# A change to a kernel

A Trainium2 kernel in Tile. Each change is traced through the code before it is run; then its result is given, and at the end why.

## The inputs

From the reference program:

~~~python
kernel_name = 'mk_sandwich_d1_jaxref_r8_cf1b76'
~~~

The reference program's inputs, by name, type and shape:

~~~text
L0_attn_x: float32 [16, 256, 256]
L0_attn_W_Q: float32 [16, 256, 128]
L0_attn_W_K: float32 [16, 256, 128]
L0_attn_W_V: float32 [16, 256, 128]
L0_attn_W_O: float32 [16, 128, 256]
L0_attn_b_Q: float32 [16, 128]
L0_attn_b_K: float32 [16, 128]
L0_attn_b_V: float32 [16, 128]
L0_attn_b_O: float32 [256]
L0_ffn_gate_W_packed: int32 [2048, 128]
L0_ffn_gate_scales: float32 [2048, 8]
L0_ffn_up_W_packed: int32 [2048, 128]
L0_ffn_up_scales: float32 [2048, 8]
L0_ffn_down_W_packed: int32 [256, 1024]
L0_ffn_down_scales: float32 [256, 64]
~~~

## The kernel

This version passes the check below.

~~~python
import math
from collections import deque
from contextlib import ExitStack
import concourse.bass as bass
import concourse.tile as tile
from concourse import mybir
from concourse._compat import with_exitstack
from concourse.masks import make_identity
F32 = mybir.dt.float32
F32R = mybir.dt.float32r
I32 = mybir.dt.int32
AF = mybir.ActivationFunctionType
ALU = mybir.AluOpType
B, S, D, H, E, FF = 16, 256, 256, 16, 128, 2048
P = 128
NT = B * S
TB = 512
NBLK = NT // TB
NG = 8
BIG = 1.0e30
EPS = 1e-5
@with_exitstack
def kernel_body(
    ctx: ExitStack,
    tc: tile.TileContext,
    x: bass.AP,
    wq: bass.AP,
    wk: bass.AP,
    wv: bass.AP,
    wo: bass.AP,
    bq: bass.AP,
    bk: bass.AP,
    bv: bass.AP,
    bo: bass.AP,
    gp: bass.AP,
    gs: bass.AP,
    up: bass.AP,
    us: bass.AP,
    dp: bass.AP,
    ds: bass.AP,
    out: bass.AP,
):
    nc = tc.nc
    qscale = -1.0 / math.sqrt(E)
    const = ctx.enter_context(tc.tile_pool(name="const", bufs=1))
    wp = ctx.enter_context(tc.tile_pool(name="w", bufs=2))
    work = ctx.enter_context(tc.tile_pool(name="work", bufs=2))
    small = ctx.enter_context(tc.tile_pool(name="small", bufs=3))
    dram = ctx.enter_context(tc.tile_pool(name="dram", bufs=1, space=bass.MemoryType.DRAM))
    ps = ctx.enter_context(tc.tile_pool(name="ps", bufs=1, space=bass.MemoryType.PSUM))
    def f(ap):
        return ap.bitcast(F32)
    ident = const.tile([P, P], F32, name="ident")
    make_identity(nc, ident)
    mask = const.tile([P, 2 * P], F32, name="mask")
    nc.gpsimd.memset(mask, 0.0)
    nc.gpsimd.affine_select(
        out=mask[:, P:], in_=mask[:, P:], pattern=[[-1, P]],
        compare_op=ALU.is_ge, fill=BIG, base=0, channel_multiplier=1,
    )
    mhalf = const.tile([P, 4], F32, name="mhalf")
    nc.gpsimd.memset(mhalf, -0.5)
    bqk = const.tile([P, 3, H], F32, name="bqk")
    bqs = const.tile([P, H], F32, name="bqs")
    bob = const.tile([P, D], F32, name="bob")
    x1d = dram.tile([NT, D], F32, name="x1d")
    XT = {}
    ready = set()
    urgent, idle = deque(), deque()
    turn = [0]
    marks = {}
    lag = [0]
    def front(ins):
        marks.setdefault(ins.ins.engine, deque(maxlen=2)).append(ins.ins)
    def step(jobs):
        while jobs:
            with ExitStack() as behind:
                for m in marks.values():
                    behind.enter_context(tc.issue_after(m[lag[0]]))
                try:
                    next(jobs[0])
                    return
                except StopIteration:
                    jobs.popleft()
    def tick(every=2, often=1):
        turn[0] += 1
        for _ in range(often):
            step(urgent)
        if turn[0] % every == 0:
            step(idle)
    def finish(jobs):
        while jobs:
            step(jobs)
    def await_(found, key):
        while key not in found:
            step(urgent if urgent else idle)
    def half(t, b, hf):
        r = b * TB + hf * S
        return t[r : r + S, :].rearrange("(t p) d -> p t d", p=P)
    pow_ins = []
    def ln_stats(srcs):
        n = len(srcs)
        st = small.tile([P, 4, 6], F32, tag="st", name="st")
        mv = small.tile([P, 4, 2], F32, tag="mv", name="mv")
        rs = small.tile([P, 4], F32, tag="rs", name="rs")
        for t in range(n):
            nc.vector.bn_stats(st[:, t, :], srcs[t])
        for t in range(n):
            nc.vector.bn_aggr(mv[:, t, :], st[:, t, :])
        nc.vector.tensor_scalar(rs[:, :n], mv[:, :n, 1], EPS, None, ALU.add)
        pow_ins[:] = [nc.gpsimd.tensor_tensor(rs[:, :n], rs[:, :n], mhalf[:, :n], ALU.pow)]
        return mv, rs
    def pairs_of_h(ap, out):
        return ap.rearrange("p (two h) -> p two h" if out else "p (h two) -> p two h", two=2)
    def ln_apply(dst, src, mv, rs, t):
        return nc.vector.tensor_scalar(dst, src, mv[:, t, 0:1], rs[:, t : t + 1], ALU.subtract, ALU.mult)
    def ln_shift(mv, rs, n):
        nb = small.tile([P, 4], F32, tag="nb", name="nb")
        nc.vector.scalar_tensor_tensor(nb[:, :n], mv[:, :n, 0], -1.0, rs[:, :n], ALU.mult, ALU.mult)
        return nb
    def ln_apply_act(dst, src, nb, rs, t):
        nc.scalar.activation(dst, src, AF.Identity, bias=nb[:, t : t + 1], scale=rs[:, t : t + 1])
    def x_load(src, b, hf):
        xs = work.tile([P, 2, D], F32, tag="xs", name="xs", bufs=4)
        nc.sync.dma_start(xs, half(src, b, hf))
        return xs
    def wide(name):
        return work.tile([P, 4, D], F32, tag="wide", name=name, bufs=4)
    def spread(hop, tr):
        to = hop.rearrange("(k j) a n -> a j k n", k=4)
        for a in range(4):
            nc.sync.dma_start(to[a], tr[32 * a : 32 * (a + 1)])
    def turn_tokens(hop, xn):
        tr = wide("xtr").rearrange("p a b -> p (a b)").rearrange("p (k m i) -> p k m i", k=4, m=8)
        for kt in range(2):
            nc.vector.transpose(
                tr[:, :, 4 * kt : 4 * kt + 4, :].rearrange("p k t i -> p t k i"),
                xn[:, :, kt * P : (kt + 1) * P].rearrange("p t (k j) -> p t k j", k=4),
            )
            yield
        spread(hop, tr.rearrange("p k m i -> p k (m i)"))
        yield
    def split_tokens(key, hop):
        xr = wide("xr")
        nc.sync.dma_start(xr, hop)
        xr = xr.rearrange("p a (m i) -> p m a i", m=8)
        for _ in range(5):
            yield
        xt = work.tile([P, 2, 2, TB], F32R, tag="xT", name="xT", bufs=4)
        for kt in range(2):
            src = xr[:, 4 * kt : 4 * kt + 4]
            hi, lo = (xt[:, h, kt, :].rearrange("p (t a i) -> p t a i", t=4, a=4) for h in range(2))
            nc.scalar.copy(hi, src)
            yield
            nc.gpsimd.tensor_tensor(lo, src, f(hi), ALU.subtract)
            yield
        XT[key] = xt
        ready.add(key)
    def ln1(b):
        xs = [x_load(x, b, hf) for hf in range(2)]
        yield
        yield
        mv, rs = ln_stats([xs[hf][:, t, :] for hf in range(2) for t in range(2)])
        yield
        yield
        yield
        xn = wide("xn")
        for t in range(4):
            ln_apply(xn[:, t, :], xs[t // 2][:, t % 2, :], mv, rs, t)
            yield
        hop = dram.tile([P, 4, 2 * P], F32, tag="xhop", name="xhop", bufs=2)
        yield from turn_tokens(hop, xn)
        yield from split_tokens((1, b), hop)
    def to_xT(b, hf, xn, tag):
        tp = ps.tile([P, 2, S], F32, tag=tag, name="tpx")
        for kt in range(2):
            for t in range(2):
                nc.tensor.transpose(
                    tp[:, kt, t * P : (t + 1) * P], xn[:, t, kt * P : (kt + 1) * P], ident
                )
        if hf == 0:
            XT[1, b] = work.tile([P, 2, 2, TB], F32R, tag="xT", name="xT", bufs=4)
        cols = slice(hf * S, (hf + 1) * S)
        hi, lo = XT[1, b][:, 0, :, cols], XT[1, b][:, 1, :, cols]
        nc.scalar.copy(hi, tp)
        return nc.vector.tensor_tensor(lo, tp, f(hi), ALU.subtract)
    def ln1_now(b):
        xs = [x_load(x, b, hf) for hf in range(2)]
        yield
        mvrs = [ln_stats([xs[hf][:, t, :] for t in range(2)]) for hf in range(2)]
        front(pow_ins[0])
        xn = wide("xn")
        for hf in range(2):
            for t in range(2):
                front(ln_apply(xn[:, 2 * hf + t, :], xs[hf][:, t, :], *mvrs[hf], t))
        w_split(0, "k")
        for hf in range(2):
            front(to_xT(b, hf, xn[:, 2 * hf : 2 * hf + 2, :], ("pk", "pq")[hf]))
        ready.add((1, b))
    W = {}
    RAW = {}
    WD = {}
    def w_raw(g, n):
        src = {"q": wq, "k": wk, "v": wv, "o": wo}[n]
        raw = work.tile([P, 512], F32, tag="raw", name=f"raw{n}", bufs=5)
        nc.sync.dma_start(raw, src[g])
        RAW[g, n] = raw
    def w_tile(n):
        return wp.tile([P, 2, 512], F32R, tag=f"w{n}", name=f"w{n}", bufs=2)
    def w_split(p, n):
        raw = RAW.pop((p, n))
        w = w_tile(n)
        c = qscale if n == "q" else 1.0
        nc.scalar.activation(w[:, 0], raw, AF.Copy, scale=c)
        if n in "vo":
            nc.gpsimd.tensor_tensor(w[:, 1], raw, f(w[:, 0]), ALU.subtract)
        else:
            nc.vector.scalar_tensor_tensor(w[:, 1], raw, c, f(w[:, 0]), ALU.mult, ALU.subtract)
        WD[p, n] = dram.tile([P, 2, 512], F32, name=f"w{n}{p}")
        nc.sync.dma_start(WD[p, n], f(w))
        if p + 1 < NG:
            w_raw(p + 1, n)
        W[p, n] = w.rearrange("p s (k c) -> p s k c", k=2)
    def split(p, n):
        w_split(p, n)
        yield
    def w_get(p, n):
        if p < NG:
            urgent.append(split(p, n))
        elif p < len(pairs):
            w = w_tile(n)
            nc.sync.dma_start(f(w), WD[p % NG, n])
            W[p, n] = w.rearrange("p s (k c) -> p s k c", k=2)
    MOVING_LAST = ((0, 0), (1, 0), (0, 1))
    STATIONARY_LAST = ((0, 0), (0, 1), (1, 0))
    def mm3(o, terms, passes=STATIONARY_LAST, start=True, stop=True, shared=False):
        todo = [(lhs(a), rhs(c)) for lhs, rhs in terms for a, c in passes]
        for i, (lhs, rhs) in enumerate(todo):
            nc.tensor.matmul(
                o, lhs, rhs, start=start and i == 0, stop=stop and i == len(todo) - 1, skip_group_check=shared
            )
    units = [(b, g, j) for b in range(NBLK) for g in range(NG) for j in range(2)]
    N = len(units)
    pairs = [(b, g) for b in range(NBLK) for g in range(NG)]
    Q, K, V, PR, PT, PH, Z, PO = {}, {}, {}, {}, {}, {}, {}, {}
    def st_qk(i):
        b, g, j = units[i]
        h = 2 * g + j
        await_(ready, (1, b))
        await_(W, (i // 2, "k"))
        await_(W, (i // 2, "q"))
        xt = XT[1, b]
        wk_, wq_ = W[i // 2, "k"], W[i // 2, "q"]
        cols = slice(j * E, (j + 1) * E)
        pk = ps.tile([P, TB], F32, tag="pk", name="pk")
        mm3(pk, [(lambda a, kt=kt: wk_[:, a, kt, cols], lambda c, kt=kt: xt[:, c, kt, :]) for kt in range(2)], MOVING_LAST)
        kh = work.tile([P, TB], F32R, tag="kh", name="kh")
        kl = work.tile([P, TB], F32R, tag="kl", name="kl")
        kr = work.tile([P, 2, P], F32, tag="kr", name="kr")
        bias = bqk[:, 1, h : h + 1]
        nc.scalar.activation(kh, pk, AF.Identity, bias=bias)
        nc.scalar.activation(kr, pk.rearrange("p (a c) -> p a c", a=2)[:, :, 0:P], AF.Identity, bias=bias)
        nc.vector.scalar_tensor_tensor(kl, pk, bias, f(kh), ALU.add, ALU.subtract)
        K[i] = (kh, kl, kr)
        pq = ps.tile([P, TB], F32, tag="pq", name="pq")
        mm3(pq, [(lambda a, kt=kt: wq_[:, a, kt, cols], lambda c, kt=kt: xt[:, c, kt, :]) for kt in range(2)], MOVING_LAST)
        qh = work.tile([P, 2, P], F32R, tag="qh", name="qh")
        ql = work.tile([P, 2, P], F32R, tag="ql", name="ql")
        qr = work.tile([P, 2, P], F32, tag="qr", name="qr")
        bias = bqs[:, h : h + 1]
        pq2 = pq.rearrange("p (a c) -> p a c", a=2)
        nc.scalar.activation(qh, pq2[:, :, P:], AF.Identity, bias=bias)
        front(nc.scalar.activation(qr, pq2[:, :, 0:P], AF.Identity, bias=bias))
        front(nc.vector.scalar_tensor_tensor(ql, pq2[:, :, P:], bias, f(qh), ALU.add, ALU.subtract))
        Q[i] = (qh, ql, qr)
    def st_v(p, hf):
        await_(W, (p, "v"))
        xt, w = XT[1, pairs[p][0]], W[p, "v"]
        pv = ps.tile([P, 2, 2 * E], F32, tag="pv", name="pv")
        for bi in range(2):
            tok = slice(bi * S + hf * P, bi * S + hf * P + P)
            mm3(pv[:, bi, :], [(lambda a, kt=kt: xt[:, a, kt, tok], lambda c, kt=kt: w[:, c, kt, :]) for kt in range(2)])
        if hf == 0:
            vh = work.tile([P, 2, 2 * E], F32R, tag="vh", name="vh")
            vl = work.tile([P, 2, 2 * E], F32R, tag="vl", name="vl")
            front(nc.scalar.copy(vh, pv))
            front(nc.vector.tensor_tensor(vl, pv, f(vh), ALU.subtract))
            V[p] = [vh, vl, None]
        else:
            vr = work.tile([P, 2, 2 * E], F32, tag="vr", name="vr")
            front(nc.scalar.copy(vr, pv))
            V[p][2] = vr
    def st_s(u):
        qh, ql, qr = Q.pop(u)
        kh, kl, kr = K.pop(u)
        pr = work.tile([P, 3, 2, P], F32, tag="pr", name="pr")
        mn = small.tile([P, 2, 2], F32, tag="mn", name="mn")
        sm = small.tile([P, 2, 2], F32, tag="sm", name="sm")
        rc = small.tile([P, 2, 2], F32, tag="rc", name="rc")
        for bi in range(2):
            sc = ps.tile([P, 3 * P], F32, tag="sc", name="sc", bufs=2)
            ks = slice(bi * S, (bi + 1) * S)
            nc.tensor.matmul(sc[:, 0:P], qr[:, bi, :], kr[:, bi, :], start=True, stop=True)
            mm3(sc[:, P:], [(lambda a: (qh, ql)[a][:, bi, :], lambda c: (kh, kl)[c][:, ks])])
            for q, cs in ((0, slice(0, P)), (1, slice(P, 3 * P))):
                nc.vector.tensor_tensor_reduce(
                    sc[:, cs], sc[:, cs], mask[:, 2 * P - (cs.stop - cs.start) :], scale=1.0, scalar=3.0e38,
                    op0=ALU.add, op1=ALU.min, accum_out=mn[:, bi, q : q + 1],
                )
            scb = sc.rearrange("p (a c) -> p a c", a=3)
            parts = ((0, slice(0, 1)), (1, slice(1, 3)))
            for q, cs in parts:
                front(
                    nc.scalar.activation(
                        pr[:, cs, bi, :], scb[:, cs, :], AF.Exp, bias=mn[:, bi, q : q + 1], scale=-1.0,
                        accum_out=sm[:, bi, q : q + 1],
                    )
                )
            front(nc.vector.reciprocal(rc[:, bi, :], sm[:, bi, :]))
            for q, cs in parts:
                nc.gpsimd.tensor_scalar(
                    pr[:, cs, bi, :], pr[:, cs, bi, :], rc[:, bi, q : q + 1], 1.0, ALU.mult, ALU.mult
                )
        PR[u] = pr
    def st_t(u):
        pr = PR.pop(u)
        tr = work.tile([P, 4, 6, 32], F32, tag="tr", name="tr")
        front(
            nc.vector.transpose(
                tr.rearrange("p k m i -> p m k i"), pr.rearrange("p c b (k j) -> p (c b) k j", k=4)
            )
        )
        hop = dram.tile([P, 4, 6 * 32], F32, tag="hop", name="hop", bufs=3)
        spread(hop, tr.rearrange("p k m i -> p k (m i)"))
        pt = work.tile([P, 4, 6, 32], F32, tag="pt", name="pt")
        nc.sync.dma_start(pt.rearrange("p a m i -> p a (m i)"), hop)
        PT[u] = pt
    def st_p(u):
        pt = PT.pop(u).rearrange("p a m i -> p m a i")
        ph = work.tile([P, 2, 2, P], F32R, tag="ph", name="ph")
        pl = work.tile([P, 2, 2, P], F32R, tag="pl", name="pl")
        pd = work.tile([P, 2, P], F32, tag="pd", name="pd")
        four = [t.rearrange("p c b (a i) -> p (c b) a i", a=4) for t in (ph, pl)]
        front(nc.scalar.copy(four[0], pt[:, 0:4]))
        nc.gpsimd.tensor_tensor(four[1], pt[:, 0:4], f(four[0]), ALU.subtract)
        front(nc.scalar.copy(pd.rearrange("p b (a i) -> p b a i", a=4), pt[:, 4:6]))
        PH[u] = (ph, pl, pd)
    def st_z(u):
        b, g, j = units[u]
        ph, pl, pd = PH.pop(u)
        vh, vl, vr = V[u // 2]
        e = slice(j * E, (j + 1) * E)
        pz = ps.tile([P, TB], F32, tag="pz", name="pz")
        for bi in range(2):
            o = pz[:, bi * S : (bi + 1) * S]
            mm3(o, [(lambda a: (vh, vl)[a][:, bi, e], lambda c: (ph, pl)[c][:, :, bi, :])], MOVING_LAST, stop=False)
            nc.tensor.matmul(o[:, P:], vr[:, bi, e], pd[:, bi, :], start=False, stop=True)
        zh = work.tile([P, TB], F32R, tag="zh", name="zh", bufs=3)
        zl = work.tile([P, TB], F32R, tag="zl", name="zl", bufs=3)
        bias = bqk[:, 2, 2 * g + j : 2 * g + j + 1]
        front(nc.scalar.activation(zh, pz, AF.Identity, bias=bias))
        front(nc.vector.scalar_tensor_tensor(zl, pz, bias, f(zh), ALU.add, ALU.subtract))
        Z[u] = (zh, zl)
    def st_o(p, half):
        b, g = pairs[p]
        await_(W, (p, "o"))
        w = W[p, "o"]
        z = [Z[2 * p + j] for j in range(2)]
        if g == 0:
            PO[b, half] = ps.tile([P, 2, D], F32, tag=f"po{half}", name="po")
        po = PO[b, half]
        for t in range(2):
            tok = slice((2 * half + t) * P, (2 * half + t + 1) * P)
            mm3(
                po[:, t, :], [(lambda a, j=j: z[j][a][:, tok], lambda c, j=j: w[:, c, j, :]) for j in range(2)],
                start=g == 0 and t == 0, stop=g == NG - 1, shared=True,
            )
        if g == NG - 1:
            if half == 0:
                PO[b] = wide("att")
            a = PO[b][:, 2 * half : 2 * half + 2, :]
            front(nc.vector.tensor_tensor(a, po, bob.unsqueeze(1).to_broadcast([P, 2, D]), ALU.add))
            if half == 1:
                urgent.append(mid(b, PO.pop(b)))
    HOP2 = {}
    def mid(b, att):
        a = [att[:, t, :] for t in range(4)]
        xs = [x_load(x, b, hf) for hf in range(2)]
        xt = [xs[t // 2][:, t % 2, :] for t in range(4)]
        mv, rs = ln_stats(a)
        yield
        yield
        for t in range(4):
            ln_apply(a[t], a[t], mv, rs, t)
            yield
            if t % 2:
                hf = t // 2
                nc.gpsimd.tensor_tensor(xs[hf], xs[hf], att[:, 2 * hf : 2 * hf + 2, :], ALU.add)
                nc.sync.dma_start(half(x1d, b, hf), xs[hf])
                yield
        mv, rs = ln_stats(xt)
        yield
        yield
        xn = wide("xn")
        for t in range(4):
            ln_apply(pairs_of_h(xn[:, t, :], True), pairs_of_h(xt[t], False), mv, rs, t)
            yield
        HOP2[b] = dram.tile([P, 4, 2 * P], F32, name=f"xhop{b}")
        yield from turn_tokens(HOP2[b], xn)
        ready.add((0, b))
    FW = {}
    FD = {}
    FSRC = {"g": (gp, gs), "u": (up, us), "d": (dp, ds)}
    def f_tile(n):
        return wp.tile([P, 2, 2, 256], F32R, tag=f"f{n}", name=f"w{n}", bufs=2)
    def f_make(g, n):
        psrc, ssrc = FSRC[n]
        def temp(dtype, name):
            return work.tile([P, 2, 256], dtype, tag="raw", name=name, bufs=5)
        ld = temp(F32, "ld")
        pk, sc = ld[:, 0, :].bitcast(I32), ld[:, 1, :]
        nc.sync.dma_start(pk, psrc[g])
        nc.sync.dma_start(sc, ssrc[g].unsqueeze(1).to_broadcast([8, 16, 256]))
        yield
        yield
        c, sg, t, v = temp(I32, "codes"), temp(F32, "sg"), temp(F32, "t"), temp(F32, "v")
        nc.vector.tensor_scalar(c[:, 0, :], pk, 15, None, ALU.bitwise_and)
        nc.vector.tensor_scalar(c[:, 1, :], pk, 4, 15, ALU.arith_shift_right, ALU.bitwise_and)
        nc.vector.tensor_scalar(sg, c, 8.0, -2.0, ALU.is_ge, ALU.mult)
        yield
        nc.vector.tensor_scalar(c, c, 7, None, ALU.bitwise_and)
        nc.vector.tensor_scalar(t, c, 4.0, 0.5, ALU.max, ALU.mult)
        yield
        nc.vector.scalar_tensor_tensor(v, c, 0.5, t, ALU.mult, ALU.add)
        nc.vector.tensor_scalar(t, c, 6.0, 8.0, ALU.max, ALU.subtract)
        nc.gpsimd.tensor_tensor(v, v, t, ALU.add)
        yield
        yield
        nc.vector.scalar_tensor_tensor(v, sg, 1.0, v, ALU.add, ALU.mult)
        nc.gpsimd.tensor_tensor(v, v, sc.unsqueeze(1).to_broadcast([P, 2, 256]), ALU.mult)
        yield
        yield
        w = f_tile(n)
        nc.scalar.copy(w[:, 0], v)
        nc.gpsimd.tensor_tensor(w[:, 1], v, f(w[:, 0]), ALU.subtract)
        FD[g, n] = dram.tile([P, 2, 2, 256], F32, name=f"f{n}{g}")
        nc.sync.dma_start(FD[g, n], f(w))
        FW[0, g, n] = w
        yield
    def f_get(sb, g, n):
        if sb == 0:
            idle.append(f_make(g, n))
        elif sb < NBLK // 2:
            w = f_tile(n)
            nc.sync.dma_start(f(w), FD[g, n])
            FW[sb, g, n] = w
    I = {}
    def st_gu(q, c):
        sb, g, bb = parts[q]
        b = 2 * sb + bb
        await_(ready, (2, b))
        for n in "gu":
            await_(FW, (sb, g, n))
        xt = XT[2, b]
        wg, wu = FW[sb, g, "g"], FW[sb, g, "u"]
        cols = slice(c * P, (c + 1) * P)
        pg = ps.tile([P, TB], F32, tag=("pk", "pq")[c], name="pg")
        mm3(pg, [(lambda a, kt=kt: wg[:, a, kt, cols], lambda s, kt=kt: xt[:, s, kt, :]) for kt in range(2)], MOVING_LAST)
        pu = ps.tile([P, TB], F32, tag="sc", name="pu", bufs=2)
        mm3(pu, [(lambda a, kt=kt: wu[:, a, kt, cols], lambda s, kt=kt: xt[:, s, kt, :]) for kt in range(2)], MOVING_LAST)
        ge = work.tile([P, TB], F32, tag="kh", name="ge")
        nc.scalar.activation(ge, pg, AF.Gelu_apprx_tanh)
        it = work.tile([P, TB], F32, tag="kl", name="it")
        nc.vector.tensor_tensor(it, pu, ge, ALU.mult)
        th, tl, bufs = (("zh", "zl", 3), ("ph", "pl", 2))[c]
        ih = work.tile([P, TB], F32R, tag=th, name="ih", bufs=bufs)
        il = work.tile([P, TB], F32R, tag=tl, name="il", bufs=bufs)
        front(nc.scalar.copy(ih, it))
        front(nc.vector.tensor_tensor(il, it, f(ih), ALU.subtract))
        I[q, c] = (ih, il)
    ACC = {}
    X1 = {}
    def st_d(q, halves, cs=(0, 1)):
        sb, g, bb = parts[q]
        b = 2 * sb + bb
        await_(FW, (sb, g, "d"))
        w = FW[sb, g, "d"]
        i = [I[q, c] for c in range(2)]
        for c in cs if len(cs) == 1 else ((0, 1),):
            c = (c,) if isinstance(c, int) else c
            for half in halves:
                if g == 0 and 0 in c:
                    ACC[b, half] = ps.tile([P, 2, D], F32, tag=(("po0", "po1"), ("pv", "pz"))[bb][half], name="pd")
                po = ACC[b, half]
                for t in range(2):
                    n = 2 * half + t
                    tok = slice(n * P, (n + 1) * P)
                    mm3(
                        po[:, t, :], [(lambda a, k=k: i[k][a][:, tok], lambda s, k=k: w[:, s, k, :]) for k in c],
                        start=g == 0 and t == 0 and 0 in c, stop=g == NG - 1 and 1 in c, shared=True,
                    )
                if g == NG - 1 and 1 in c:
                    a = work.tile([P, 2, D], F32, tag="fa", name="fa")
                    front(nc.vector.tensor_copy(a, po))
                    urgent.append(end(b, half, a))
    def end(b, half, a):
        r = b * TB + half * S
        xs = X1[b][half]
        mv, rs = ln_stats([a[:, t, :] for t in range(2)])
        yield
        yield
        nb = ln_shift(mv, rs, 2)
        for t in range(2):
            ln_apply_act(a[:, t, :], a[:, t, :], nb, rs, t)
        (nc.vector if b == NBLK - 1 else nc.gpsimd).tensor_tensor(xs, xs, a, ALU.add)
        nc.sync.dma_start(out[r : r + S, :].rearrange("(t p) d -> p t d", p=P), xs)
        yield
    def scale_bias():
        nc.gpsimd.tensor_scalar(bqs, bqk[:, 0, :], qscale, 1.0, ALU.mult, ALU.mult)
        yield
    first = ln1_now(0)
    next(first)
    for n in "kqvo":
        w_raw(0, n)
    nc.sync.dma_start(bqk[:, 0, :], bq)
    nc.sync.dma_start(bqk[:, 1, :], bk)
    nc.sync.dma_start(bqk[:, 2, :], bv)
    nc.sync.dma_start(bob, bo.unsqueeze(0).to_broadcast([P, D]))
    warm = ps.tile([P, 4, P], F32, tag="pz", name="warm")
    for n in range(24):
        nc.tensor.transpose(warm[:, n % 4, :], ident, ident)
    urgent.append(first)
    finish(urgent)
    urgent.append(scale_bias())
    for n in "qv":
        urgent.append(split(0, n))
    finish(urgent)
    for n in "kq":
        w_get(1, n)
    w_get(0, "o")
    w_get(1, "v")
    for i in range(-3, N + 1):
        p = i // 2
        odd = i % 2 == 1
        if p >= 0:
            if not odd and p < len(pairs):
                b, g = pairs[p]
                if g == 1 and b + 1 < NBLK:
                    urgent.append(ln1(b + 1))
                if b == NBLK - 1 and 1 <= g < 4:
                    f_get(0, 0, "gud"[g - 1])
                if b == NBLK - 1 and 4 <= g < 6:
                    urgent.append(split_tokens((2, g - 4), HOP2[g - 4]))
                for n in "kqv":
                    w_get(p + 2, n)
            if odd:
                w_get(p + 1, "o")
        if 0 <= i + 2 < N:
            st_s(i + 2)
            tick()
        fills = [None, None]
        if not odd and p - 1 >= 0:
            fills = [lambda hf=hf: st_o(p - 1, hf) for hf in range(2)]
        if odd and 0 <= p + 1 < len(pairs):
            fills = [lambda hf=hf: st_v(p + 1, hf) for hf in range(2)]
        if fills[0]:
            fills[0]()
            tick()
        if 0 <= i < N:
            st_z(i)
            tick()
        if i + 3 < N:
            st_qk(i + 3)
            tick()
            tick()
        if fills[1]:
            fills[1]()
            tick()
        if 0 <= i + 2 < N:
            st_t(i + 2)
        if 0 <= i + 1 < N:
            st_p(i + 1)
            tick()
    parts = [(sb, g, bb) for sb in range(NBLK // 2) for g in range(NG) for bb in range(2)]
    lag[0] = -1
    for q in range(len(parts) + 1):
        stages = []
        if q < len(parts):
            sb, g, bb = parts[q]
            if bb == 0:
                if g + 1 < NG:
                    for n in "gud":
                        f_get(sb, g + 1, n)
                else:
                    for n in "gud":
                        f_get(sb + 1, 0, n)
            if g == 3 and sb + 1 < NBLK // 2:
                b = 2 * sb + 2 + bb
                await_(ready, (0, b))
                urgent.append(split_tokens((2, b), HOP2[b]))
            if g == NG - 2:
                b = 2 * sb + bb
                X1[b] = [x_load(x1d, b, hf) for hf in range(2)]
            stages.extend((st_gu, (q, c)) for c in range(2))
        if 0 < q < len(parts):
            stages.extend((st_d, (q - 1, (hf,))) for hf in range(2))
            stages = [stages[n] for n in (0, 2, 1, 3)]
        elif q > 0:
            stages.extend((st_d, (q - 1, (0, 1), (c,))) for c in range(2))
        for st, args in stages:
            st(*args)
            tick(1, 2 if q < 2 or q >= len(parts) - 2 else 1)
    finish(urgent)
_OUTS = [((NT, D), "float32")]
def kernel(**inputs):
    import numpy as np
    import concourse.bacc as bacc
    from concourse.bass_utils import run_bass_kernel_spmd
    a = {n.removeprefix("L0_"): np.asarray(v) for n, v in inputs.items()}
    def heads(w):
        return w.reshape(NG, 2, 2, P, E).transpose(0, 3, 2, 1, 4).reshape(NG, P, 512)
    def rows(w):
        return w.reshape(NG, P, 2, P).transpose(0, 3, 2, 1).reshape(NG, P, 256)
    def row_scales(s):
        return s.reshape(NG, P, 2, 8).transpose(0, 3, 2, 1).reshape(NG, 8, 256)
    laid = {
        "x": a["attn_x"].reshape(NT, D),
        "wq": heads(a["attn_W_Q"]),
        "wk": heads(a["attn_W_K"]),
        "wv": heads(a["attn_W_V"]),
        "wo": a["attn_W_O"].reshape(NG, 2, E, D).transpose(0, 2, 1, 3).reshape(NG, P, 512),
        "bq": a["attn_b_Q"].T,
        "bk": a["attn_b_K"].T,
        "bv": a["attn_b_V"].T,
        "bo": a["attn_b_O"],
        "gp": rows(a["ffn_gate_W_packed"]),
        "gs": row_scales(a["ffn_gate_scales"]),
        "up": rows(a["ffn_up_W_packed"]),
        "us": row_scales(a["ffn_up_scales"]),
        "dp": a["ffn_down_W_packed"].reshape(D, NG, P).transpose(1, 2, 0),
        "ds": a["ffn_down_scales"].reshape(D, NG, 8).transpose(1, 2, 0),
    }
    nc = bacc.Bacc("TRN2", target_bir_lowering=False, num_devices=1, dynamic_dma_scratch_size=1024)
    arrays, args = {}, []
    for name, v in laid.items():
        v = np.ascontiguousarray(v)
        arrays[f"in_{name}"] = v
        args.append(nc.dram_tensor(f"in_{name}", v.shape, mybir.dt.from_np(v.dtype), kind="ExternalInput").ap())
    for i, (shape, dtype) in enumerate(_OUTS):
        dt = mybir.dt.from_np(np.dtype(dtype))
        args.append(nc.dram_tensor(f"out_{i}", shape, dt, kind="ExternalOutput").ap())
    with tile.TileContext(nc) as tc:
        kernel_body(tc, *args)
    r = run_bass_kernel_spmd(nc, [arrays], core_ids=[0])
    return r.results[0]["out_0"].reshape(B, S, D)
~~~

## The check

Each version is built for the chip and then run in the instruction-level simulator with its race detector on. The run must end, and the outputs must be finite and agree with the reference within bounds. A version can fail by a data race, a semaphore race, a deadlock, NaN or inf, wrong values, a read of memory that it has not written, or a refusal by the build. The simulator fills memory that was never written with NaN and refuses most reads of bytes that still belong to an earlier tile. Tile gives a tile its slot at its first write; tiles of one tag take their slots in the order in which the code first writes them, while other ready work may be reordered; a deadlock over slots is found when the kernel is built. The race detector takes semaphore waits and drains, with what follows from them, as order. Queue order serves between TensorE's matmuls and transposes, except in the row-tile case below; on another engine it does not order a compute instruction's write after an earlier compute instruction's read, whatever the distance. It also counts as data races, when nothing orders them, two engines on one PSUM bank and 32-partition quadrant, reads included; two matmuls from different row tiles of one tiling mode into one bank and quadrant; and two Pool instructions in which different Q7 cores both read or both write the same 16 partitions, the cores being counted from each operand's start partition. A wait on an engine's compute instruction covers its earlier compute instructions. Most reads of SBUF or PSUM bytes last written under another tensor's name are refused, padding included.

## Change 1, to the kernel above

~~~diff
--- before.py
+++ after.py
@@ -66,6 +66,13 @@
     x1d = dram.tile([NT, D], F32, name="x1d")
     XT = {}
     ready = set()
+    queue = [None]
+    def dma(dst, src):
+        if queue[0] is None:
+            queue[0] = nc.sync.dma_start(dst, src).ins
+            return
+        with tc.issue_after(queue[0]):
+            queue[0] = nc.sync.dma_start(dst, src).ins
     urgent, idle = deque(), deque()
     turn = [0]
     marks = {}
@@ -82,8 +89,14 @@
                     return
                 except StopIteration:
                     jobs.popleft()
+    late = deque()
+    def overdue(now):
+        while late and late[0][0] <= now:
+            _, do, args = late.popleft()
+            do(*args)
     def tick(every=2, often=1):
         turn[0] += 1
+        overdue(turn[0])
         for _ in range(often):
             step(urgent)
         if turn[0] % every == 0:
@@ -122,14 +135,14 @@
         nc.scalar.activation(dst, src, AF.Identity, bias=nb[:, t : t + 1], scale=rs[:, t : t + 1])
     def x_load(src, b, hf):
         xs = work.tile([P, 2, D], F32, tag="xs", name="xs", bufs=4)
-        nc.sync.dma_start(xs, half(src, b, hf))
+        dma(xs, half(src, b, hf))
         return xs
     def wide(name):
         return work.tile([P, 4, D], F32, tag="wide", name=name, bufs=4)
     def spread(hop, tr):
         to = hop.rearrange("(k j) a n -> a j k n", k=4)
         for a in range(4):
-            nc.sync.dma_start(to[a], tr[32 * a : 32 * (a + 1)])
+            dma(to[a], tr[32 * a : 32 * (a + 1)])
     def turn_tokens(hop, xn):
         tr = wide("xtr").rearrange("p a b -> p (a b)").rearrange("p (k m i) -> p k m i", k=4, m=8)
         for kt in range(2):
@@ -138,13 +151,16 @@
                 xn[:, :, kt * P : (kt + 1) * P].rearrange("p t (k j) -> p t k j", k=4),
             )
             yield
+        for _ in range(6):
+            yield
         spread(hop, tr.rearrange("p k m i -> p k (m i)"))
-        yield
+        for _ in range(2):
+            yield
     def split_tokens(key, hop):
         xr = wide("xr")
-        nc.sync.dma_start(xr, hop)
+        dma(xr, hop)
         xr = xr.rearrange("p a (m i) -> p m a i", m=8)
-        for _ in range(5):
+        for _ in range(7):
             yield
         xt = work.tile([P, 2, 2, TB], F32R, tag="xT", name="xT", bufs=4)
         for kt in range(2):
@@ -203,7 +219,7 @@
     def w_raw(g, n):
         src = {"q": wq, "k": wk, "v": wv, "o": wo}[n]
         raw = work.tile([P, 512], F32, tag="raw", name=f"raw{n}", bufs=5)
-        nc.sync.dma_start(raw, src[g])
+        dma(raw, src[g])
         RAW[g, n] = raw
     def w_tile(n):
         return wp.tile([P, 2, 512], F32R, tag=f"w{n}", name=f"w{n}", bufs=2)
@@ -216,11 +232,13 @@
             nc.gpsimd.tensor_tensor(w[:, 1], raw, f(w[:, 0]), ALU.subtract)
         else:
             nc.vector.scalar_tensor_tensor(w[:, 1], raw, c, f(w[:, 0]), ALU.mult, ALU.subtract)
-        WD[p, n] = dram.tile([P, 2, 512], F32, name=f"w{n}{p}")
-        nc.sync.dma_start(WD[p, n], f(w))
+        W[p, n] = w.rearrange("p s (k c) -> p s k c", k=2)
         if p + 1 < NG:
             w_raw(p + 1, n)
-        W[p, n] = w.rearrange("p s (k c) -> p s k c", k=2)
+        late.append((turn[0] + 6, w_keep, (p, n, w)))
+    def w_keep(p, n, w):
+        WD[p, n] = dram.tile([P, 2, 512], F32, name=f"w{n}{p}")
+        dma(WD[p, n], f(w))
     def split(p, n):
         w_split(p, n)
         yield
@@ -228,8 +246,9 @@
         if p < NG:
             urgent.append(split(p, n))
         elif p < len(pairs):
+            overdue(turn[0] + 6)
             w = w_tile(n)
-            nc.sync.dma_start(f(w), WD[p % NG, n])
+            dma(f(w), WD[p % NG, n])
             W[p, n] = w.rearrange("p s (k c) -> p s k c", k=2)
     MOVING_LAST = ((0, 0), (1, 0), (0, 1))
     STATIONARY_LAST = ((0, 0), (0, 1), (1, 0))
@@ -333,7 +352,7 @@
         hop = dram.tile([P, 4, 6 * 32], F32, tag="hop", name="hop", bufs=3)
         spread(hop, tr.rearrange("p k m i -> p k (m i)"))
         pt = work.tile([P, 4, 6, 32], F32, tag="pt", name="pt")
-        nc.sync.dma_start(pt.rearrange("p a m i -> p a (m i)"), hop)
+        dma(pt.rearrange("p a m i -> p a (m i)"), hop)
         PT[u] = pt
     def st_p(u):
         pt = PT.pop(u).rearrange("p a m i -> p m a i")
@@ -396,7 +415,6 @@
             if t % 2:
                 hf = t // 2
                 nc.gpsimd.tensor_tensor(xs[hf], xs[hf], att[:, 2 * hf : 2 * hf + 2, :], ALU.add)
-                nc.sync.dma_start(half(x1d, b, hf), xs[hf])
                 yield
         mv, rs = ln_stats(xt)
         yield
@@ -405,6 +423,8 @@
         for t in range(4):
             ln_apply(pairs_of_h(xn[:, t, :], True), pairs_of_h(xt[t], False), mv, rs, t)
             yield
+        for hf in range(2):
+            dma(half(x1d, b, hf), xs[hf])
         HOP2[b] = dram.tile([P, 4, 2 * P], F32, name=f"xhop{b}")
         yield from turn_tokens(HOP2[b], xn)
         ready.add((0, b))
@@ -419,8 +439,8 @@
             return work.tile([P, 2, 256], dtype, tag="raw", name=name, bufs=5)
         ld = temp(F32, "ld")
         pk, sc = ld[:, 0, :].bitcast(I32), ld[:, 1, :]
-        nc.sync.dma_start(pk, psrc[g])
-        nc.sync.dma_start(sc, ssrc[g].unsqueeze(1).to_broadcast([8, 16, 256]))
+        dma(pk, psrc[g])
+        dma(sc, ssrc[g].unsqueeze(1).to_broadcast([8, 16, 256]))
         yield
         yield
         c, sg, t, v = temp(I32, "codes"), temp(F32, "sg"), temp(F32, "t"), temp(F32, "v")
@@ -443,16 +463,15 @@
         w = f_tile(n)
         nc.scalar.copy(w[:, 0], v)
         nc.gpsimd.tensor_tensor(w[:, 1], v, f(w[:, 0]), ALU.subtract)
+        for _ in range(3):
+            yield
         FD[g, n] = dram.tile([P, 2, 2, 256], F32, name=f"f{n}{g}")
-        nc.sync.dma_start(FD[g, n], f(w))
-        FW[0, g, n] = w
+        dma(FD[g, n], f(w))
         yield
     def f_get(sb, g, n):
-        if sb == 0:
-            idle.append(f_make(g, n))
-        elif sb < NBLK // 2:
+        if sb < NBLK // 2:
             w = f_tile(n)
-            nc.sync.dma_start(f(w), FD[g, n])
+            dma(f(w), FD[g, n])
             FW[sb, g, n] = w
     I = {}
     def st_gu(q, c):
@@ -513,7 +532,9 @@
         for t in range(2):
             ln_apply_act(a[:, t, :], a[:, t, :], nb, rs, t)
         (nc.vector if b == NBLK - 1 else nc.gpsimd).tensor_tensor(xs, xs, a, ALU.add)
-        nc.sync.dma_start(out[r : r + S, :].rearrange("(t p) d -> p t d", p=P), xs)
+        for _ in range(1 if b == NBLK - 1 else 4):
+            yield
+        dma(out[r : r + S, :].rearrange("(t p) d -> p t d", p=P), xs)
         yield
     def scale_bias():
         nc.gpsimd.tensor_scalar(bqs, bqk[:, 0, :], qscale, 1.0, ALU.mult, ALU.mult)
@@ -522,10 +543,10 @@
     next(first)
     for n in "kqvo":
         w_raw(0, n)
-    nc.sync.dma_start(bqk[:, 0, :], bq)
-    nc.sync.dma_start(bqk[:, 1, :], bk)
-    nc.sync.dma_start(bqk[:, 2, :], bv)
-    nc.sync.dma_start(bob, bo.unsqueeze(0).to_broadcast([P, D]))
+    dma(bqk[:, 0, :], bq)
+    dma(bqk[:, 1, :], bk)
+    dma(bqk[:, 2, :], bv)
+    dma(bob, bo.unsqueeze(0).to_broadcast([P, D]))
     warm = ps.tile([P, 4, P], F32, tag="pz", name="warm")
     for n in range(24):
         nc.tensor.transpose(warm[:, n % 4, :], ident, ident)
@@ -535,10 +556,6 @@
     for n in "qv":
         urgent.append(split(0, n))
     finish(urgent)
-    for n in "kq":
-        w_get(1, n)
-    w_get(0, "o")
-    w_get(1, "v")
     for i in range(-3, N + 1):
         p = i // 2
         odd = i % 2 == 1
@@ -547,14 +564,10 @@
                 b, g = pairs[p]
                 if g == 1 and b + 1 < NBLK:
                     urgent.append(ln1(b + 1))
-                if b == NBLK - 1 and 1 <= g < 4:
-                    f_get(0, 0, "gud"[g - 1])
+                if b == 1 and g == 0:
+                    idle.extend(f_make(fg, n) for fg in range(NG) for n in "gud")
                 if b == NBLK - 1 and 4 <= g < 6:
                     urgent.append(split_tokens((2, g - 4), HOP2[g - 4]))
-                for n in "kqv":
-                    w_get(p + 2, n)
-            if odd:
-                w_get(p + 1, "o")
         if 0 <= i + 2 < N:
             st_s(i + 2)
             tick()
@@ -578,22 +591,20 @@
             tick()
         if 0 <= i + 2 < N:
             st_t(i + 2)
+        for pn, n in ((p + 3, "k"), (p + 3, "q")) if odd else ((p + 2, "v"), (p + 1, "o")):
+            w_get(pn, n)
         if 0 <= i + 1 < N:
             st_p(i + 1)
             tick()
     parts = [(sb, g, bb) for sb in range(NBLK // 2) for g in range(NG) for bb in range(2)]
+    finish(idle)
+    for n in "gud":
+        f_get(0, 0, n)
     lag[0] = -1
     for q in range(len(parts) + 1):
         stages = []
         if q < len(parts):
             sb, g, bb = parts[q]
-            if bb == 0:
-                if g + 1 < NG:
-                    for n in "gud":
-                        f_get(sb, g + 1, n)
-                else:
-                    for n in "gud":
-                        f_get(sb + 1, 0, n)
             if g == 3 and sb + 1 < NBLK // 2:
                 b = 2 * sb + 2 + bb
                 await_(ready, (0, b))
@@ -610,6 +621,9 @@
         for st, args in stages:
             st(*args)
             tick(1, 2 if q < 2 or q >= len(parts) - 2 else 1)
+        if q < len(parts) and bb == 0:
+            for n in "gud":
+                f_get(*((sb, g + 1) if g + 1 < NG else (sb + 1, 0)), n)
     finish(urgent)
 _OUTS = [((NT, D), "float32")]
 def kernel(**inputs):
~~~

### Trace

1. Hunks in order.
- `queue`/`dma`: each sync DMA is traced under `tc.issue_after(queue[0])`, so it is queued behind the previous one.
- `late`/`overdue`: postponed calls, keyed on `turn[0]`; `tick` runs them.
- `x_load`, `spread`, `split_tokens`, `w_raw`, `st_t` and the bias loads use `dma`; `turn_tokens` and `split_tokens` gain yields.
- `w_split`: the store to `WD` moves to `w_keep`, six turns later; `w_get` flushes `late`.
- `mid`: the `x1d` stores move after the second `ln_apply` loop.
- `f_make`: three yields before the `FD` store, no `FW[0,...]`; `f_get` loads for every `sb`.
- `end`: 4 yields (1 for block 7) before the output DMA.
- Main loop: prologue `w_get` calls dropped, others moved after `st_t`; all 24 `f_make` jobs go to `idle` at b=1, g=0; `finish(idle)`; `f_get` moves after the stages.

2. Weights, tags `wk/wq/wv/wo`, two slots. At i=-3, `st_qk(0)` uses pair 0, split in the prologue, and then k and q of pair 1 are appended. At i=-1, `st_v(0)` finds `W[0,"v"]`, and `st_qk(2)` awaits pair 1. At odd i=2p+1, `w_get(p+3,"k")` takes the slot of pair p+1, last read by `st_qk(2p+3)` one iteration before. At even i, v of p+2 takes the slot of v of p, read at i=2p-1, and o of p+1 takes that of p-1, read by `st_o(p-1)` earlier in that iteration. No DMA at the head of the chain waits for a later reader here.

3. Could `w_keep` read a slot after its successor is written? Prologue splits are due at turn 6. There are 2 ticks at i=-3 and 3 at i=-2, so turn 6 is the first tick of i=-1, before pair 2's splits are appended. Later splits of one tag's slot are two pairs apart, more than six turns. For p>=8, `overdue(turn[0] + 6)` empties `late` before `w_tile(n)`, and `WD[0,...]` was stored long before. Closed.

4. Tag `raw`, five slots: `f_make` needs `ld`, `c`, `sg`, `t`, `v`, all five. The jobs start at i=16, and their third step makes the last four. `st_o(7)` at i=16 awaits `W[7,"o"]`, which consumes the last raw weight before a third idle step can occur. Thereafter the jobs run one by one. Closed.

5. `FD`/`FW`: `finish(idle)` completes all 24 stores before `f_get(0,0,n)`. At q=2 the load of g=2 follows `st_d(1,...)`, the last reader of g=0, in the code. The trip at q=62 asks for `sb=4`, and `if sb < NBLK // 2` skips it. Closed.

6. `mid` and `xs` (four slots): urgent jobs run first in, first out, and each job's `xs` accesses end within the job. The postponed `x1d` store reads `xs[hf]` after `ln_apply`, which only reads `xt`; the tile is unaltered between. Phase 2 fills four slots at g=6, and the previous `end` jobs finish well before the next g=6. Closed.

7. `end` and tag `fa`. `a = work.tile([P, 2, D], F32, tag="fa", name="fa")` has no `bufs`, so it gets the pool's two slots. Each pair of blocks makes four such tiles, a1 to a4. Question: can a3 and a4 get slots with the longer `end`?

8. First occurrence, q=15 and q=16, one step per tick. The order is gu, d(half 0), gu, d(half 1).
- q=15 gives a1 and e0 steps 1 and 2, then a2 and e0 step 3, which includes the add that last reads a1.
- q=16: steps 4, 5, 6 are spent on e0's bare yields while a3 is made; a4's copy is traced before e1 starts.
- e1's first step comes at q=17, after `st_gu(17,0)`. With `lag[0] = -1` it is queued behind that call's `il`, not behind a4's copy.
- e1's third step is queued behind `il` of `st_gu(17,1)`. Those `il` instructions use `zh/zl/ph/pl` slots released by `st_d(14)` and `st_d(15)` matmuls, and do not depend on a4's copy.
So the a4 copy can wait while other vector work passes it. No cycle is forced at this point.

9. Last occurrence, q=63 and q=64, where `tick` makes two steps. Block 6 (e0, e1) is not `NBLK - 1`, so it has `range(1 if b == NBLK - 1 else 4)` = 4 extra yields. The queue is taken as empty before; any residue only delays e1 further.
- q=63, d(62, half 0): a1 copied, e0 appended; steps 1, 2.
- gu(63,1): step 3 (apply and add, first extra yield) and step 4.
- d(62, half 1): a2 copied, e1 appended; e0 steps 5 and 6, the last extra yield.
- q=64, `st_d(63,(0,1),(0,))`: no copy. Then e0 step 7 (DMA), and its end; e1 step 1 (`ln_stats`).
- q=64, `st_d(63,(0,1),(1,))`: one call runs both halves, so it traces a3's copy and then a4's copy with no tick between. Each is `front(nc.vector.tensor_copy(a, po))`.

10. At that moment a1 is finished with, so a3 takes its slot. a4 needs either a2's slot or a3's. a2 is still to be read by e1's third step: `ln_apply_act` and the gpsimd add.

11. How is e1's third step ordered? `step` enters `tc.issue_after(m[lag[0]])` for each mark, and the latest vector mark is now a4's copy. The third step begins with `nb = ln_shift(mv, rs, 2)`, a `nc.vector.scalar_tensor_tensor`, so this instruction is queued behind a4's copy on VectorE. `ln_apply_act(a[:, t, :], ..., nb, rs, t)` needs `nb`.
The circle: a4's copy waits for the release of a2; that release waits for the activations and add of e1; these wait for `nb`; `nb` is queued behind a4's copy. By that edge `ln_shift` cannot pass the copy.
The other slot gives no way out: a3 is read by e2, whose `bn_stats` is traced later under the same mark.

12. Was the same place sound before? The old `end` had three yields. At q=63, e0 took steps 1, 2, then 3 and its end, with e1 begun only after a2: e1 steps 1 and 2 ran at the d(half 1) tick, and step 3 at the first tick of q=64. All of a2's readers were thus traced before a4's copy. The added yields in `end` are what move them behind it.

13. Weighing. The weight, `raw`, `FD` and `xs` reorderings close. The `fa` cycle at q=64 rests on two slots, a fixed count of steps and an explicit queue edge, so it stands on every schedule. It is a cycle over slots, found when the kernel is built, before any race or value can be examined. The forecast is a deadlock.

Verdict before the run: it deadlocks (chance of passing: 5 in 100).

### Result

The version deadlocked.

~~~text
DeadlockException: Deadlock detected!
Tile fa_21029 (needed by I-21030, InstTensorCopy from kernel.py::523) is waiting for a slot of tag 'fa' (without tag= or offset=, a tile's tag is its name) of pool 'work' (bufs=2); all of that tag's slots are held by fa_20991, fa_21021.
If the tiles on a line above must be live at the same time, raise bufs= for their tag or give some of them another tag.
  line 666, in kernel: with tile.TileContext(nc) as tc:
~~~

## Trying a fix

Steps 9 to 11 found this fault. `fa_21029`, written by I-21030 at line 523, is a4; the holders `fa_20991` and `fa_21021` are a2 and a3 on `bufs=2`. A third slot covers all three live tiles and keeps the postponed output DMAs.

~~~diff
--- before.py
+++ after.py
@@ -520,5 +520,5 @@
                     )
                 if g == NG - 1 and 1 in c:
-                    a = work.tile([P, 2, D], F32, tag="fa", name="fa")
+                    a = work.tile([P, 2, D], F32, tag="fa", name="fa", bufs=3)
                     front(nc.vector.tensor_copy(a, po))
                     urgent.append(end(b, half, a))
~~~

At q=64 the slots hold a2, a3 and a4, because a1's readers were traced at q=63, before a2's copy. The a4 copy then needs nothing behind it. At q=16 a1 is likewise finished with. The slot adds 2 KiB per partition to roughly 198 KiB, under about 222 with this kernel's `dynamic_dma_scratch_size=1024`. A race or wrong value that the deadlock hid is the remaining risk; the traced reorderings show none, so passing is likely. Chance of passing: 82 in 100.

The patched version passed the check.

The run confirms that a third `fa` slot ends the deadlock, and nothing that it hid fails the check; the patched version was not run on a chip. The patch cures the fault. It adds no order and takes back no line of the change; it gives up 2 KiB of SBUF per partition. The forecast's space totals were never measured: the build's acceptance shows only that the tiles fit.

## Why change 1 failed

The rule, that a tile gets its slot at its first write, comes from the check's description, and the message names the waiting write and the two holders; the edge that closes the circle comes from `step`, which queues a job's instructions behind the marked ones. Before the change the shorter `end` traced all readers of a2 before a4's copy, so two slots were enough.

On a chip. The build stops while the instructions are being ordered, so no program exists and nothing reaches a chip.

On a chip. The build stops while the instructions are being ordered, so no program exists and nothing reaches a chip.

The trace in hindsight. Step 11 decided it: e1's `ln_shift` is queued behind a4's copy. Step 9's count recounts: steps 1 and 2, then 3 and 4, then 5 and 6 at q=63, then 7 with e1's first step at q=64. Step 8's trip at q=15 to q=17 also recounts and forces no cycle.

The result confirms two slots as the limit and likely the trip at q=64. The patched version passed with `fa` alone altered, which settles the weight, `raw`, `FD` and `xs` closings for the check.

To carry over. When yields are added to a job that reads pooled tiles, recount, at each trip whose order of stages or count of steps differs (here the last), how many such tiles are written before the oldest job's last read is traced. Compare that with bufs, and check whether an ordering edge queues that read behind the waiting write.
